# A change to a kernel

A Trainium2 kernel in raw Bass. Each change is traced through the code before it is run; then its result is given, and at the end why.

## The inputs

From the reference program:

~~~python
kernel_name = 'mk_seq_postln_d1_jaxref_r4_386a6e'
_drawn_inputs = setup_inputs
def setup_inputs(seed: int=0):
    np.random.seed(seed)
    _w = jnp.asarray
    def _L0_attn_setup():
        import jax, jax.numpy as jnp
        import numpy as np
        B, N, D = (2, 1024, 512)
        H, DH, W = (8, 128, 128)
        SCALE = 8.0
        def _l2norm(t):
            return t / jnp.maximum(jnp.linalg.norm(t, axis=-1, keepdims=True), 1e-12)
        key = jax.random.key(seed)
        ks = jax.random.split(key, 5)
        return {'x': jax.random.normal(ks[0], (B, N, D), jnp.float32), 'Wq': jax.random.normal(ks[1], (H * DH, D), jnp.float32) * 0.02, 'Wkv': jax.random.normal(ks[2], (2 * H * DH, D), jnp.float32) * 0.02, 'q_scale': jnp.ones((DH,), jnp.float32), 'k_scale': jnp.ones((DH,), jnp.float32), 'Wg': jax.random.normal(ks[3], (H, D), jnp.float32) * 0.02, 'bg': jnp.zeros((H,), jnp.float32), 'Wo': jax.random.normal(ks[4], (D, H * DH), jnp.float32) * 0.02}
    _L0_attn_in = _L0_attn_setup()
    def _L0_ffn_setup():
        import jax, jax.numpy as jnp
        import numpy as np
        B, S, DIM = (2, 512, 512)
        INTER = 256
        E = 8
        K = 2
        N_SHARED = 1
        ROUTE_SCALE = 1.0
        key = jax.random.key(seed)
        ks = jax.random.split(key, 8)
        s_in = 1.0 / np.sqrt(DIM)
        s_hid = 1.0 / np.sqrt(INTER)
        return {'x': jax.random.normal(ks[0], (B, S, DIM), dtype=jnp.float32), 'gate_w': jax.random.normal(ks[1], (E, DIM), dtype=jnp.float32) * s_in, 'w1': jax.random.normal(ks[2], (E, INTER, DIM), dtype=jnp.float32) * s_in, 'w2': jax.random.normal(ks[3], (E, DIM, INTER), dtype=jnp.float32) * s_hid, 'w3': jax.random.normal(ks[4], (E, INTER, DIM), dtype=jnp.float32) * s_in, 'ws1': jax.random.normal(ks[5], (N_SHARED * INTER, DIM), dtype=jnp.float32) * s_in, 'ws2': jax.random.normal(ks[6], (DIM, N_SHARED * INTER), dtype=jnp.float32) * s_hid, 'ws3': jax.random.normal(ks[7], (N_SHARED * INTER, DIM), dtype=jnp.float32) * s_in}
    _L0_ffn_in = _L0_ffn_setup()
    _d = {'L0_attn_x': _L0_attn_in['x'], 'L0_attn_Wq': _L0_attn_in['Wq'], 'L0_attn_Wkv': _L0_attn_in['Wkv'], 'L0_attn_q_scale': _L0_attn_in['q_scale'], 'L0_attn_k_scale': _L0_attn_in['k_scale'], 'L0_attn_Wg': _L0_attn_in['Wg'], 'L0_attn_bg': _L0_attn_in['bg'], 'L0_attn_Wo': _L0_attn_in['Wo'], 'L0_ffn_gate_w': _L0_ffn_in['gate_w'], 'L0_ffn_w1': _L0_ffn_in['w1'], 'L0_ffn_w2': _L0_ffn_in['w2'], 'L0_ffn_w3': _L0_ffn_in['w3'], 'L0_ffn_ws1': _L0_ffn_in['ws1'], 'L0_ffn_ws2': _L0_ffn_in['ws2'], 'L0_ffn_ws3': _L0_ffn_in['ws3']}
    _x0 = _d['L0_attn_x']
    _d['L0_attn_x'] = jax.random.normal(jax.random.fold_in(jax.random.key(seed), 1), (4, 1024, 512), dtype=_x0.dtype)
    del _x0
    return _d
def setup_inputs(seed=0):
    import zlib
    import numpy as np
    out = dict(_drawn_inputs(seed))
    spreads = {'L0_attn_q_scale': (1.0, 0.6), 'L0_attn_k_scale': (1.0, 0.6), 'L0_attn_bg': (0.0, 0.8)}
    factors = {'L0_attn_Wq': 2.705, 'L0_attn_Wg': 5.837}
    for name, (base, spread) in spreads.items():
        noise = np.random.default_rng([zlib.crc32(name.encode()), seed]).standard_normal(out[name].shape)
        drawn = base * np.exp(spread * noise) if base else spread * noise
        out[name] = jnp.asarray(drawn.astype(out[name].dtype))
    for name, factor in factors.items():
        out[name] = (out[name] * factor).astype(out[name].dtype)
    return out
~~~

## The kernel

This version passes the check below. Parts that the changes do not touch are left out, as marked.

~~~python
from contextlib import ExitStack
import concourse.bass as bass
from concourse import mybir
ALU = mybir.AluOpType
ACT = mybir.ActivationFunctionType
F32 = mybir.dt.float32
F32R = mybir.dt.float32r
BF16 = mybir.dt.bfloat16
U32 = mybir.dt.uint32
I32 = mybir.dt.int32
AX_X = mybir.AxisListType.X
P = 128
D = 512
DC = D // P
H = 8
T = 4096
NT = T // P
BLOCKS = 8
E = 8
I = 256
IC = I // P
EPS = 1e-5
BIG = 1e38
GRP = 512
HPG = GRP // P
# ... lines 26 to 32 stand in the diff
NQ = NX + NT
NCOL = 3 * H * P + H + E
DG = D + E
NSC = 2 * NT
RS = 24
# ... lines 38 to 44 stand in the diff
            return ctx.enter_context(nc.semaphore(name))
        def sbuf(stack, name, shape, dt=F32):
            return stack.enter_context(nc.sbuf_tensor(name, shape, dt))
        bank = [ctx.enter_context(nc.psum_tensor(f"bank{i}", [P, GRP], F32)) for i in range(8)]
        psA, psS, psT, psO, psY = bank[0:2], bank[2:4], bank[4:6], bank[6], bank[7]
# ... lines 50 to 131 left out
        sb = ExitStack()
        s3 = ExitStack()
        zs = sbuf(s3, "zs", [P, NT - S1, D])
# ... lines 135 to 142 left out
        sbuf(s1, "to_the_low_parts", [P, E, DC, GRP])
        w13_f = [sbuf(s1, f"w13_f{e}", [P, DC, GRP]) for e in range(E)]
        s1.close()
        w13h = sbuf(sb, "w13h", [P, E, DC, GRP], F32R)
        w13l = sbuf(sb, "w13l", [P, E, DC, GRP], F32R)
        slot_t = sbuf(sb, "slot_t", [P, 2 * P])
        sh13h = sbuf(sb, "sh13h", [P, DC, GRP], F32R)
        bx = sbuf(sb, "bx", [P, 4, D])
        bh = sbuf(sb, "bh", [P, 2, DC, P], F32R)
        bl = sbuf(sb, "bl", [P, 2, DC, P], F32R)
        gg = sbuf(sb, "gg", [P, 2, I])
        gTh = sbuf(sb, "gTh", [P, 2, IC, P], F32R)
        sh2h = sbuf(sb, "sh2h", [P, IC, GRP], F32R)
        eo = sbuf(sb, "eo", [P, 2, D])
        s2 = ExitStack()
        sh2_raw = sbuf(s2, "sh2_raw", [P, IC, GRP])
        s2.close()
        sh2l = sbuf(sb, "sh2l", [P, IC, GRP], F32R)
# ... lines 161 to 167 stand in the diff
        dst_u = sbuf(sb, "dst_u", [P, NX], U32)
        slot_f = sbuf(sb, "slot_f", [P, 2, NX])
        slot_w = sbuf(sb, "slot_w", [P, NX])
        expert_of = sbuf(sb, "expert_of", [P, NX], I32)
        ones_e = sbuf(sb, "ones_e", [P, E])
        jp = sbuf(sb, "jp", [P, E])
        small = sbuf(sb, "small", [P, 6, E])
        small_i = sbuf(sb, "small_i", [P, 2, E], I32)
        blk_f = sbuf(sb, "blk_f", [P, E])
        blk_u = sbuf(sb, "blk_u", [P, E], U32)
        idxc = sbuf(sb, "idxc", [P, E, 1], U32)
        dstc = sbuf(sb, "dstc", [P, E, 1], U32)
        sbuf(sb, "to_the_shared_low_part", [P, 3 * H * P // 2 - NX * (E + 7) - 14 * E])
        sh13l = sbuf(sb, "sh13l", [P, DC, GRP], F32R)
        gTl = sbuf(sb, "gTl", [P, 2, IC, P], F32R)
        sbuf(sb, "to_the_end_of_xr", [P, 2 * DG - 2 * IC * P])
        bx2 = sbuf(sb, "bx2", [P, 1, D])
        sb.close()
# ... lines 186 to 237 left out
        x2_out = [sem(f"x2_out{i}") for i in range(2)]
# ... lines 239 to 254 left out
        f_hi = sem("f_hi")
        f_lo = sem("f_lo")
# ... lines 257 to 267 left out
        dstc_s = sem("dstc_s")
        tx_s = sem("tx_s")
# ... lines 270 to 274 left out
        tg_s = sem("tg_s")
        gt_s = sem("gt_s")
# ... lines 277 to 284 stand in the diff
        gab_s = sem("gab_s")
        y_s = sem("y_s")
# ... lines 287 to 295 left out
        PROJ = ["q0", "k0", "q1", "k1", "v0", "v1", "v2"]
        QKV_COLS = {"q0": 0, "k0": H * P, "q1": GRP, "k1": H * P + GRP, "v0": 2 * H * P, "v1": 2 * H * P + GRP,
                    "v2": 2 * H * P + GRP + GRP // 2}
        QKV_WIDTH = {"v1": GRP // 2, "v2": GRP // 2 + H + E}
        PROJ_QK = ["q0", "k0", "q1", "k1"]
        W_LOADS = ["q0", "k0", "q1", "k1", "v0", "v1"]
# ... lines 302 to 304 left out
        def in_steps(eng, step):
            for s in range(3 * G):
                step(s, s % G, group=((s - 4) // G if s >= 4 else None))
            with eng.Fori(3, NG) as i:
                for j in range(G):
                    step(G * i + j, j, middle=True, group=i - 2)
        def routed(g, k):
            return 2 + RS * g + k
        def settled(eng):
            eng.sem_inc(turns[eng.engine], 1)
        def stages(s, middle):
            return (middle or s < NT), (middle or 1 <= s <= NT), (middle or s >= 2)
        def kind(q):
            return None if q < 0 or q >= NQ else "ex" if S1 <= q < S1 + NX else "sh"
        def row(q, q0):
            return q - S1 if kind(q0) == "ex" else q if q0 < S1 else q - NX
        def interior(q):
            return S1 + 4 <= q < S1 + NX - 4
# ... lines 323 to 329 stand in the diff
            b = place(q0)
            return bx[:, b, :] if b < 4 else bx2[:, b - 4, :]
        def landed(q, q0):
            if kind(q0) == "ex":
                return bxg_in[place(q0)], 4 * (row(q, q0) - q0 % 4) + 16
            return bx_in[place(q0)], 16 * (row(q, q0) // 5 + 1)
        def place_free(q, q0):
# ... lines 337 to 360 stand in the diff
        assert sorted(ORDER) == list(range(PAIRS))
        assert all(c < EARLY or at >= 2 * c + 2 - S1 for c, at in zip(ORDER, AT))
        AFTER = range(PAIRS, PAIRS + 2)
        def pair_at(q0):
            return AT.index(q0 - FIRST) if q0 - FIRST in AT else None
        def z_of(n):
            c = ORDER[n]
            return ga[:, n % 4, :, :] if c < EARLY else zs[:, 2 * c - S1:2 * c - S1 + 2, :]
# ... lines 369 to 371 left out
        def _(sp):
            sp.dma_start(xt[:, 0, :, :], xT[:, 0:P].rearrange("(c p) n -> p c n", p=P)).then_inc(xt_in[0], 16)
            for n in range(NW):
                if n >= 6:
                    sp.wait_ge(w_lo, n - 5)
                if n < 6:
                    c0 = [0, H * P, GRP, H * P + GRP, 2 * H * P, 2 * H * P + GRP][n]
# ... lines 379 to 382 left out
            def weights(e):
                src = w13T[e, :, :].rearrange("(c p) n -> p c n", p=P)
                sp.dma_start(w13_f[e][:, :, :], src).then_inc(w13_in[e], 16)
            def load(q, q0):
                sp.dma_start(rows_of(q0), x2_d[row(q, q0) * P:(row(q, q0) + 1) * P, :]).then_inc(bx_in[place(q0)], 16)
            def store_rows(w, par):
                sp.wait_ge(x2_s, w + 1)
                settled(sp)
                for dst in (x2_d, eo_d):
                    sp.dma_start(dst[bass.ds(w * P, P), :], xr[:, par, 0:D]).then_inc(x2_out[par], 16)
                sp.dma_start(eo_d[bass.ds(w * P + T, P), :], zero_d).then_inc(zero_out, 16)
            def step(s, j, middle=False, group=None):
                par = j % 2
                proj_on, attn_on, out_on = stages(s, middle)
                if middle or s + 1 < NT:
                    if middle or s >= 1:
                        sp.wait_ge(x_lo, s)
                        settled(sp)
                    sp.dma_start(xt[:, 1 - par, :, :],
                                 xT[:, bass.ds((s + 1) * P, P)].rearrange("(c p) n -> p c n", p=P))\
# ... lines 403 to 409 stand in the diff
                if middle or s >= 2:
                    sp.wait_ge(x2_out[par], 32 * (s // 2) if not middle else 16 * (s - par))
                    settled(sp)
                sp.dma_start(xr[:, par, 0:D], x[bass.ds(s * P, P), :]).then_inc(xr_in[par], 16)
                if not middle and s == 0:
                    sp.dma_start(wo_n[:, :, :], wo.rearrange("(c p) k -> p c k", p=P)).then_inc(wo_n_in, 16)
                if not middle and s == 1:
                    sp.wait_ge(kv_clear, 2)
                    sp.dma_start(zero_d.rearrange("p (h d) -> p h d", d=P), kTh[:, 1, 0:HPG, :].bitcast(F32)).then_inc(zero_in, 16)
                if not middle and s == 2:
                    sp.wait_ge(wog_s, 1)
                    sp.dma_start(sh_raw[:, :, :], w13T[E, :, :].rearrange("(c p) n -> p c n", p=P)).then_inc(sh_in, 16)
            in_steps(sp, step)
            sp.wait_ge(proj, 7 * NT)
            sp.wait_ge(x_lo, NT + 1)
            sp.wait_ge(ss_s, 4 * NT)
            for q in range(3):
                load(q, q)
            weights(0)
            sp.wait_ge(sim_s, 4 * NT)
            sp.dma_start(sh2_raw[:, :, :], w2T[E, :, :].rearrange("(c p) n -> p c n", p=P)).then_inc(sh2_in, 16)
# ... lines 431 to 436 stand in the diff
            def load_second(q, q0):
                b = q0 % 2
                if q0 >= S1 + 2:
                    sp.wait_ge(w2_lo, row(q, q0) - 1)
                    settled(sp)
                e = nc.values_load(expert_of[0:1, bass.ds(row(q, q0), 1)], engines=[mybir.EngineType.SP], min_val=0,
                                   max_val=E - 1, skip_runtime_bounds_check_because="it is a count cut off at E - 1")
                sp.dma_start(w2_raw[:, b, :, :],
                             w2T[bass.ds(e, 1), :, :].rearrange("a (c p) n -> p (a c) n", p=P)).then_inc(w2_in[b], 16)
            def load_pair(n):
# ... lines 447 to 449 left out
                for dst, src in ((ga, eo_d), (gb, eo_d[T:2 * T, :])):
                    sp.dma_start(dst[:, b, :, :],
# ... lines 452 to 463 left out
            def step(q, q0):
                par = q0 % 2
                if q0 + 1 == S1:
                    sp.wait_ge(experts_s, 1)
                if kind(q0 + 1) == "ex":
                    load_second(q + 1, q0 + 1)
                for k in ((5, 6) if q0 == 3 else (q0 + 3,)):
# ... lines 471 to 482 stand in the diff
                if pair_at(q0) is not None:
                    combine(pair_at(q0))
            tile_steps(sp, step)
            for n in AFTER:
                combine(n)
            for q in o_out:
                sp.wait_ge(q, 16 * NT // 2)
        @block.gpsimd
        def _(pool):
# ... lines 492 to 501 left out
            pool.memset(empty[:, :, 0], float(2 * T)).then_inc(tok0, 1)
# ... lines 503 to 511 left out
            pool.affine_select(out=ident[:, :], in_=ident[:, :], compare_op=ALU.not_equal, fill=1.0, base=0,
                               pattern=[[-1, P]], channel_multiplier=1).then_inc(consts, 1)
            pool.affine_select(out=mask[:, 1, :], in_=mask[:, 1, :], compare_op=ALU.is_ge, fill=BIG, base=0,
                               pattern=[[-1, P]], channel_multiplier=1).then_inc(consts, 1)
            pool.affine_select(out=mask[:, 0, :], in_=mask[:, 0, :], compare_op=ALU.is_ge, fill=BIG, base=0,
                               pattern=[[1, P]], channel_multiplier=-1).then_inc(consts, 1)
            for i in range(0, NT // 2, BLOCKS // 2):
                pool.memset(flag[:, i:i + 1], BIG).then_inc(consts, 1)
            def group_constants():
                pool.iota(rec[:, :, :, 0], pattern=[[P, G], [T, 2]], base=0, channel_multiplier=1,
                          allow_small_or_imprecise_dtypes=True).then_inc(rec_id, 1)
                pool.iota(rec_last[:, :, :, 0], pattern=[[P, G], [T, 2]], base=T - G * P, channel_multiplier=1,
# ... lines 524 to 526 left out
                pool.iota(rev[:, :], pattern=[[-1, E]], base=E, channel_multiplier=0,
                          allow_small_or_imprecise_dtypes=True).then_inc(route_const, 1)
                pool.iota(e_base[:, :], pattern=[[T, E]], base=0, channel_multiplier=0,
                          allow_small_or_imprecise_dtypes=True).then_inc(route_const, 1)
                pool.iota(carry[:, :], pattern=[[T, E]], base=0, channel_multiplier=0,
                          allow_small_or_imprecise_dtypes=True).then_inc(route_const, 1)
                pool.wait_ge(route_const, 6)
                pool.affine_select(out=tri[:, :], in_=tri[:, :], compare_op=ALU.is_ge, fill=0.0, base=-1,
                                   pattern=[[1, P]], channel_multiplier=-1).then_inc(route_const, 1)
            def table_constants():
                pool.wait_ge(wo_s, 2 * NT)
                pool.iota(jx[:, :, :], pattern=[[1, NX], [0, E]], base=0, channel_multiplier=0,
                          allow_small_or_imprecise_dtypes=True).then_inc(b_const, 1)
# ... lines 540 to 546 stand in the diff
            def scatter_records(g, tiles):
                last = isinstance(g, int) and g == NG - 1
                slots, records = (slot_last, rec_last) if last else (slot_u, rec)
# ... lines 550 to 553 left out
                for t in tiles:
                    for k in range(2):
                        pool.indirect_dma_start(out=slot_d,
                                                out_offset=bass.IndirectOffsetOnAxis(slots[:, k, t:t + 1], 0),
                                                in_=records[:, t, k, :], in_offset=None).then_inc(scat, 16)
            def next_ids(g):
                pool.wait_ge(scat, 32 * G * (g + 1))
                settled(pool)
                pool.tensor_scalar(rec[:, :, :, 0], rec[:, :, :, 0], float(G * P), None, ALU.add).then_inc(rec_id, 1)
# ... lines 563 to 576 left out
            def step(s, j, middle=False, group=None):
                par = j % 2
                proj_on, attn_on, out_on = stages(s, middle)
                power(4 * s, first=(not middle and s == 0))
                if out_on:
                    row_power(s - 2)
                power(4 * s + 1)
                if attn_on:
                    normalise(s - 1, 0)
                power(4 * s + 2)
                if attn_on:
                    normalise(s - 1, 1)
                power(4 * s + 3)
                if middle or s + 1 < NT:
                    split_x(s + 1, 1 - par, first=(not middle and s == 0))
                if not middle and s == 1:
                    group_constants()
                if j == 0 and middle:
                    next_ids(group - 1)
                if j == 1 and group is not None:
                    if not middle:
                        pool.wait_ge(tok_zero, 16)
                    scatter_records(group, range(G))
            in_steps(pool, step)
            pool.wait_ge(f_hi, 1)
# ... lines 602 to 604 left out
            normalise(NT - 1, 1)
            next_ids(NG - 3)
            row_power(NT - 1)
# ... lines 608 to 612 left out
            pool.indirect_dma_start(out=slot_t[0:NX, :], out_offset=None, in_=slot_d.rearrange("(r c) a -> r (c a)", c=P),
                                    in_offset=bass.IndirectOffsetOnAxis(blk_u[0:NX, 0:1], 0)).then_inc(tok_in, 16)
            def gather(q, q0):
# ... lines 616 to 618 left out
                pool.tensor_copy(idxc[:, b, :], idx_u[:, bass.ds(row(q, q0), 1)]).then_inc(idxc_s, 1)
                pool.wait_ge(idxc_s, row(q, q0) + 1)
                settled(pool)
# ... lines 622 to 642 stand in the diff
                pool.tensor_tensor(ga[:, b, :, :], ga[:, b, :, :], gb[:, b, :, :], ALU.add).then_inc(gab_s, 1)
            def pair_power(n):
                b = n % 2
# ... lines 646 to 648 left out
                pool.tensor_scalar(rs2[:, b, :], mv2[:, b, :, 1], EPS, None, ALU.add).then_inc(fve, 1)
# ... lines 650 to 654 left out
            def step(q, q0):
                if kind(q0 + 3) == "ex":
                    if q0 + 3 == S1:
                        pool.wait_ge(idx_s, 1)
# ... lines 659 to 664 stand in the diff
                    add_pair(0)
                if pair_at(q0) is not None:
                    n = pair_at(q0)
                    if n + 1 < PAIRS:
                        add_pair(n + 1)
                    pair_power(n)
            tile_steps(pool, step)
        @block.scalar
        def _(act):
# ... lines 674 to 678 left out
            def weight_high(n):
                act.wait_ge(w_in[n % 6], 16 * (n // 6 + 1))
                if n < 6:
                    c0 = QKV_COLS[W_LOADS[n]]
                    dst = wh[:, :, c0:c0 + GRP]
                else:
                    act.wait_ge(w_lo, 6)
                    dst = woh[:, (n - 6) * HPG:(n - 5) * HPG, 0:D]
                act.activation(dst, stage[n % 6], ACT.Copy).then_inc(w_hi, 1)
# ... lines 688 to 691 left out
            act.activation(wh[:, :, 3 * H * P + H:NCOL], wgs[:, 1, :, :], ACT.Copy).then_inc(wg_split, 1)
            weight_high(1)
            def weight_hi(e, chunks=slice(0, DC)):
                act.wait_ge(w13_in[e], 16)
                act.activation(w13h[:, e, chunks, :], w13_f[e][:, chunks, :], ACT.Copy).then_inc(f_hi, 1)
            def split_b(q, q0):
                par = q0 % 2
                act.wait_ge(tx_s, q + 1)
                if q0 >= 2:
                    act.wait_ge(h_s, q - 1)
                act.activation(bh[:, par, :, :], bank[par][:, :], ACT.Copy).then_inc(bx_hi, 1)
# ... lines 703 to 707 left out
            def heads_T(u, g, par, middle):
# ... lines 709 to 718 left out
                act.activation(kTh[:, par, g * HPG:(g + 1) * HPG, :], psT[1][:, :], ACT.Copy).then_inc(qk_hi, 1)
# ... lines 720 to 725 left out
            def p_T(u, g, first):
                for b in range(2):
# ... lines 728 to 730 left out
                    act.activation(pT[:, 2 * b:2 * b + 2, :], psT[b][:, :], ACT.Copy).then_inc(ptev, 1)
            def o_high(u, g, first):
# ... lines 733 to 735 left out
                act.activation(oh[:, g * HPG:(g + 1) * HPG, :], psO[:, :], ACT.Copy).then_inc(o_hi, 1)
            def v_copy(s, g, par, wait):
# ... lines 738 to 740 left out
                if g == 0:
                    act.activation(vv[:, par, 0:HPG, :], psA[0][:, :], ACT.Copy).then_inc(v_s, 1)
# ... lines 743 to 745 left out
                act.activation(vv[:, par, HPG + 2:H, :], psY[:, 0:GRP // 2], ACT.Copy).then_inc(v_s, 1)
# ... lines 747 to 754 left out
            def step(s, j, middle=False, group=None):
                par = j % 2
                proj_on, attn_on, out_on = stages(s, middle)
                u, w = s - 1, s - 2
                first = not middle and s == 0
                u_first = not middle and s == 1
                squares(s, 0, 4 * s, first=first)
                if first:
                    for n in (2, 3, 4):
                        weight_high(n)
                        squares(0, n - 1, n - 1)
                    for n in (5, 6, 7):
                        weight_high(n)
                    v_copy(0, 0, 0, False)
                if attn_on:
                    if u_first:
                        act.wait_ge(tok_zero, 16)
                    heads_T(u, 0, 1 - par, middle)
                    gate_exp(u, u_first)
                    heads_T(u, 1, 1 - par, middle)
                if j == 0 and group is not None:
                    route_exp(group)
                if attn_on:
                    exps(u, 0)
                if not first:
                    squares(s, 1, 4 * s + 1)
                    squares(s, 2, 4 * s + 2)
                if attn_on:
                    exps(u, 1)
                if not first:
                    squares(s, 3, 4 * s + 3)
                if u_first:
                    act.wait_ge(wog_s, 1)
                    act.activation(woh[:, :, D:DG], psO[:, 0:H * E].rearrange("p (h e) -> p h e", e=E), ACT.Copy)\
                       .then_inc(wog_hi, 1)
                if attn_on:
                    p_T(u, 0, u_first)
                    o_high(u, 0, u_first)
                if not first:
                    v_copy(s, 0, par, attn_on)
                if attn_on:
                    p_T(u, 1, False)
                    o_high(u, 1, u_first)
                v_copy(s, 1, par, attn_on)
            in_steps(act, step)
            def turned(q, q0):
                par = q0 % 2
                act.wait_ge(tg_s, q + 1)
                if q0 >= 2:
                    act.wait_ge(eo_s, q - 1)
                act.activation(gTh[:, par, :, :], bank[4 + par][:, 0:I], ACT.Copy).then_inc(gt_s, 1)
            def silu(q, q0):
# ... lines 807 to 810 left out
                act.activation(gg[:, par, :], bank[2 + par][:, 0:I], ACT.Silu).then_inc(sil_s, 1)
            def second_hi(q, q0):
                par = q0 % 2
                act.wait_ge(w2_in[par], 8 * (row(q, q0) - par) + 16)
# ... lines 815 to 823 stand in the diff
            u = NT - 1
            heads_T(u, 0, u % 2, True)
            gate_exp(u, False)
            act.wait_ge(sh_in, 16)
            act.wait_ge(proj, 7 * NT)
            act.wait_ge(x_lo, NT + 1)
            act.activation(sh13h[:, :, :], sh_raw[:, :, :], ACT.Copy).then_inc(f_hi, 1)
# ... lines 831 to 844 left out
            turned(0, 0)
            split_b(3, 3)
# ... lines 847 to 852 stand in the diff
                    if n >= 2:
                        act.wait_ge(o_out[n % 2], 32 * (n // 2))
# ... lines 855 to 859 left out
            def step(q, q0):
                par = q0 % 2
                if q0 + 1 < NQ:
                    split_b(q + 1, q0 + 1)
# ... lines 864 to 889 stand in the diff
            for n in AFTER:
                combine(n)
        @block.tensor
        def _(pe):
            def turn_tokens(q, q0):
                par = q0 % 2
                pe.wait_ge(*landed(q, q0))
                if q0 >= 2:
                    pe.wait_ge(bx_lo, q - 1)
# ... lines 899 to 909 stand in the diff
                par = q0 % 2
                pe.wait_ge(bx_lo, q + 1)
                if q0 >= 2:
                    pe.wait_ge(g_s, q - 1)
# ... lines 914 to 924 stand in the diff
                for c in chunks:
                    for k, (a, b) in enumerate(((bh, hi), (bh, lo), (bl, hi))):
                        mm = pe.matmul(bank[2 + par][:, :], a[:, par, c, :], b[:, c, :], start=(c == 0 and k == 0),
                                       stop=(c == DC - 1 and k == 2))
                if DC - 1 in chunks:
                    mm.then_inc(h_s, 1)
            def turn_g(q, q0):
# ... lines 932 to 935 left out
                for m in range(IC):
                    mm = pe.transpose(bank[4 + par][:, m * P:(m + 1) * P], gg[:, par, m * P:(m + 1) * P], ident[:, :])
                mm.then_inc(tg_s, 1)
            def expert_out(q, q0):
                par = q0 % 2
                pe.wait_ge(gt_lo, q + 1)
                if q0 >= 2:
                    pe.wait_ge(*taken(q - 2, q0 - 2))
                if q0 == 0:
                    pe.wait_ge(sh2_lo, 1)
                if kind(q0) == "ex":
                    pe.wait_ge(w2_lo, row(q, q0) + 1)
# ... lines 948 to 954 left out
                mm.then_inc(eo_s, 1)
# ... lines 956 to 1079 left out
            def step(s, j, middle=False, group=None):
                par = j % 2
                proj_on, attn_on, out_on = stages(s, middle)
                u, w = s - 1, s - 2
                first = not middle and s == 0
                u_first = not middle and s == 1
                w_first = not middle and s == 2
                counted = group if j == 1 else None
                if u_first:
                    pe.wait_ge(consts, 8)
                if first:
                    sum_gate()
                project(s, "q0", par, first)
                if attn_on:
                    turn_qk(u, 0, u_first)
                if out_on:
                    project_out(w, w_first, group=counted)
                if attn_on:
                    scores(u, 0, u_first)
                    turn_qk(u, 1, u_first)
                project(s, "k0", par, first, s_out=out_on, group=counted)
                if attn_on:
                    scores(u, 1, u_first)
                project(s, "q1", par, first)
                project(s, "k1", par, first)
                if u_first:
                    gate_of_wo()
                if attn_on:
                    turn_p(u, 0)
                project(s, "v0", par, first)
                if attn_on:
                    values(u, 0, u_first)
                    turn_p(u, 1)
                project(s, "v1", par, first)
                project(s, "v2", par, first, s_out=out_on)
                if attn_on:
                    values(u, 1, u_first)
# ... lines 1117 to 1127 left out
            pe.wait_ge(masked, 8 * NT - 2)
            hidden(0, 0)
            turn_p(u, 0)
            pe.wait_ge(masked, 8 * NT)
# ... lines 1132 to 1139 left out
            pe.wait_ge(ptev, 4 * NT)
            turn_g(0, 0)
            pe.wait_ge(rt, routed(NG - 2, 17))
            pe.wait_ge(res_s, 2 * NT - 1)
# ... lines 1144 to 1146 left out
            pe.wait_ge(o_lo, 2 * NT)
            expert_out(0, 0)
            pe.wait_ge(res_s, 2 * NT)
            expert_out(1, 1)
            def step(q, q0):
                if q0 == SLOT_Q:
                    pe.wait_ge(tok_in, 16)
                    pe.wait_ge(gt_lo, q0 - 1)
                    rows = slot_t[0:NX, :].rearrange("j (p a) -> j p a", a=2)
                    for n in range(2):
                        pe.transpose(bank[4 + q0 % 2][:, I + n * NX:I + (n + 1) * NX], rows[:, :, n], ident[0:NX, 0:NX])\
                          .then_inc(tok_turned, 1)
                if q0 + 1 < NQ:
                    turn_tokens(q + 1, q0 + 1)
                turn_g(q - 1, q0 - 1)
                if q0 < NQ:
                    hidden(q, q0)
                if q0 == 3:
                    pe.wait_ge(gt_lo, 2)
                    count_choices(NG - 1, bank[4 + q0 % 2][:, I:GRP])
                expert_out(q - 1, q0 - 1)
            tile_steps(pe, step)
        @block.vector
        def _(dve):
            dve.memset(vv[:, 1, :, :], 0.0).then_inc(kv_clear, 1)
            def weight_low(n):
                dve.wait_ge(w_hi, n + 1)
                if n < 6:
                    c0 = QKV_COLS[W_LOADS[n]]
                    hi, lo = wh[:, :, c0:c0 + GRP], wl[:, :, c0:c0 + GRP]
                else:
                    hi, lo = (q[:, (n - 6) * HPG:(n - 5) * HPG, 0:D] for q in (woh, wol))
                dve.tensor_tensor(lo, stage[n % 6], hi.bitcast(F32), ALU.subtract).then_inc(w_lo, 1)
            dve.wait_ge(gate_sum, 1)
            dve.scalar_tensor_tensor(out=wgs[:, 1, :, :], in0=psO[:, 0:E].unsqueeze(1).to_broadcast([P, DC, E]),
                                     scalar=-1.0 / D, in1=wgs[:, 1, :, :], op0=ALU.mult, op1=ALU.add)\
# ... lines 1183 to 1185 left out
            for n, cols in enumerate((slice(3 * H * P, 3 * H * P + H), slice(3 * H * P + H, NCOL))):
                ins = dve.tensor_tensor(wl[:, :, cols], wgs[:, n, :, :], wh[:, :, cols].bitcast(F32), ALU.subtract)
            ins.then_inc(wg_split, 1)
            weight_low(1)
            dve.wait_ge(small_in, 48)
            dve.scalar_tensor_tensor(out=qks[:, :], in0=qks[:, :], scalar=-8.0, in1=ksc[:, :],
# ... lines 1192 to 1198 stand in the diff
            def split_b(q, q0):
                par = q0 % 2
                dve.wait_ge(bx_hi, q + 1)
                dve.tensor_tensor(bl[:, par, :, :].rearrange("p c n -> p (c n)"), bank[par][:, :],
                                  bh[:, par, :, :].rearrange("p c n -> p (c n)").bitcast(F32), ALU.subtract)\
                   .then_inc(bx_lo, 1)
            def sums(s, j, first=False):
# ... lines 1206 to 1209 left out
                dve.tensor_reduce(ssum[:, :], sq[:, :].rearrange("p (h d) -> p h d", d=P), AX_X, ALU.add)\
# ... lines 1211 to 1250 left out
            def gate_scale(u, g, first):
# ... lines 1252 to 1255 left out
                dve.scalar_tensor_tensor(out=gden[:, c], in0=ez[:, c], scalar=1.0, in1=esum[:, c],
                                         op0=ALU.add, op1=ALU.mult).then_inc(gden_s, 1)
# ... lines 1258 to 1266 left out
            def add_gate(s, par, first=False, early=False):
# ... lines 1268 to 1273 left out
                dve.tensor_copy(xr[:, par, D:DG], psY[:, GRP // 2 + H:GRP // 2 + H + E]).then_inc(z_read, 1)
# ... lines 1275 to 1288 left out
            def layernorm_stats(src, n, bn, m, v, prev):
# ... lines 1290 to 1296 left out
                dve.tensor_scalar(vareps[:, :], mv[:, 1:2], EPS, None, ALU.add).then_inc(v, 1)
# ... lines 1298 to 1311 left out
            def finish_rows(w, par, t):
# ... lines 1313 to 1316 left out
                dve.tensor_copy(logits[:, t, :], xr[:, par, D:DG]).then_inc(lg_read, 1)
# ... lines 1318 to 1361 left out
            def step(s, j, middle=False, group=None):
# ... lines 1363 to 1401 left out
                if u_first:
                    dve.wait_ge(wog_hi, 1)
                    dve.tensor_tensor(wol[:, :, D:DG], psO[:, 0:H * E].rearrange("p (h e) -> p h e", e=E),
                                      woh[:, :, D:DG].bitcast(F32), ALU.subtract).then_inc(wog_lo, 1)
# ... lines 1406 to 1421 left out
            in_steps(dve, step)
            def gate_hidden(q, q0):
                par = q0 % 2
                dve.wait_ge(sil_s, q + 1)
                dve.tensor_tensor(gg[:, par, :], bank[2 + par][:, I:2 * I], gg[:, par, :], ALU.mult).then_inc(g_s, 1)
            def turned_low(q, q0):
                par = q0 % 2
                dve.wait_ge(gt_s, q + 1)
                if q0 == 0:
                    dve.wait_ge(x2_out[0], 32 * NT // 2)
                if q0 >= 2:
                    dve.wait_ge(eo_s, q - 1)
                dve.tensor_tensor(gTl[:, par, :, :].rearrange("p c n -> p (c n)"), bank[4 + par][:, 0:I],
                                  gTh[:, par, :, :].rearrange("p c n -> p (c n)").bitcast(F32), ALU.subtract)\
                   .then_inc(gt_lo, 1)
            def second_low(q, q0):
                par = q0 % 2
# ... lines 1439 to 1450 stand in the diff
            heads_low(u, 1, u % 2, False)
            add_rows(u - 1, 0, 1)
# ... lines 1453 to 1469 left out
            route_rank(NG - 2, psA[1][:, DG - D // 2:], NG - 1)
# ... lines 1471 to 1475 left out
            route_shift(NG - 1, 18)
            split_b(3, 3)
# ... lines 1478 to 1485 stand in the diff
                ins.then_inc(rt, 1)
                dve.wait_ge(rt, tail[0])
            def place_blocks():
                dve.wait_ge(b_const, 4)
                then(dve.tensor_tensor(small[:, 0, :], carry[:, :], e_base[:, :], ALU.subtract))
                then(dve.tensor_scalar(small_i[:, 0, :], small[:, 0, :], float(P - 1), None, ALU.add))
                then(dve.tensor_scalar(small_i[:, 1, :], small_i[:, 0, :], 7, None, ALU.arith_shift_right))
                then(dve.tensor_copy(small[:, 1, :], small_i[:, 1, :]))
                then(dve.tensor_tensor_scan(small[:, 2, :], ones_e[:, :], small[:, 1, :], 0.0, ALU.mult, ALU.add))
                then(dve.tensor_scalar(small[:, 3, :], small[:, 1, :], -1.0, float(T // P), ALU.mult, ALU.add))
                then(dve.tensor_scalar(small[:, 4, :], small[:, 2, :], jp[:, 0:1], None, ALU.is_le))
                then(dve.tensor_tensor(small[:, 5, :], small[:, 4, :], small[:, 3, :], ALU.mult))
                then(dve.tensor_reduce(blk_f[:, 0:1], small[:, 5, :], AX_X, ALU.add))
                then(dve.tensor_tensor(blk_f[:, 1:2], blk_f[:, 0:1], jp[:, 0:1], ALU.add))
                dve.tensor_copy(blk_u[:, 0:1], blk_f[:, 1:2]).then_inc(blk_s, 1)
            def place_experts():
                then(dve.tensor_tensor(jx[:, :, :], jx[:, :, :], small[:, 2, :].unsqueeze(1).to_broadcast([P, NX, E]),
                                       ALU.is_ge))
                then(dve.tensor_reduce(slot_f[:, 0, :], jx[:, :, :], AX_X, ALU.add))
                dve.tensor_scalar(expert_of[:, :], slot_f[:, 0, :], float(E - 1), None, ALU.min).then_inc(experts_s, 1)
            def slot_contents():
# ... lines 1507 to 1517 left out
                dve.tensor_scalar(idx_u[:, :], slot_f[:, 0, :], float(T - 1), None, ALU.min).then_inc(idx_s, 1)
            def total(n):
# ... lines 1520 to 1522 left out
                if ORDER[n] >= EARLY:
                    dve.wait_ge(res_s2, 2 * ORDER[n] + 2)
                    dve.tensor_tensor(z, z, ga[:, n % 4, :, :], ALU.add).then_inc(y_s, 1)
# ... lines 1526 to 1538 left out
            def step(q, q0):
                if q0 == SLOT_Q:
                    slot_contents()
# ... lines 1542 to 1551 stand in the diff
                if q0 < NQ:
                    gate_hidden(q, q0)
                if q0 == 4:
# ... lines 1555 to 1564 stand in the diff
            for n in AFTER:
                combine(n)
_INS = ["x", "xT", "wqkvT", "woT", "wo", "wgT", "bg", "qs", "ks", "gateT", "w13T", "w2T"]
def kernel(**inputs):
# ... lines 1569 to 1573 left out
    x = a["L0_attn_x"].reshape(T, D)
# ... lines 1575 to 1577 left out
    laid = {
        "x": x,
        "xT": _np.pad(x.T, ((0, 0), (0, P))),
        "wqkvT": _np.concatenate([a["L0_attn_Wq"], a["L0_attn_Wkv"]], axis=0).T,
# ... lines 1582 to 1601 left out
~~~

## The check

Each version is built for the chip and then run in the instruction-level simulator with its race detector on. The run must end, and the outputs must be finite and agree with the reference within bounds. A version can fail by a data race, a semaphore race, a deadlock, NaN or inf, wrong values, a read of memory that it has not written, or a refusal by the build. The simulator fills memory that was never written with NaN and refuses most reads of bytes that still belong to an earlier tile.

## Change 1, to the kernel above

~~~diff
--- before.py
+++ after.py
@@ -26,7 +26,6 @@
 NX = (2 * T + E * (P - 1)) // P
 NX += NX % 2
 S1 = 12
-PEEL = 16
 G = 2
 NG = NT // G
 SLOTS = E * T + NX * P
@@ -38,7 +37,7 @@
 def block_kernel(nc, x, xT, wqkvT, woT, wo, wgT, bg, qs, ks, gateT, w13T, w2T, out):
     x2_d = nc.dram_tensor("x2_d", [T, D], F32, kind="Internal").ap()
     slot_d = nc.dram_tensor("slot_d", [SLOTS, 2], F32, kind="Internal").ap()
-    eo_d = nc.dram_tensor("eo_d", [2 * T + 2 * P, D], F32, kind="Internal").ap()
+    eo_d = nc.dram_tensor("eo_d", [2 * T + 4 * P, D], F32, kind="Internal").ap()
     zero_d = nc.dram_tensor("zero_d", [P, D], F32, kind="Internal").ap()
     with ExitStack() as ctx:
         def sem(name):
@@ -161,7 +160,7 @@
         w2_raw = sbuf(sb, "w2_raw", [P, 2, IC, GRP])
         w2h = sbuf(sb, "w2h", [P, 2, IC, GRP], F32R)
         w2l = sbuf(sb, "w2l", [P, 2, IC, GRP], F32R)
-        sbuf(sb, "to_the_tables", [P, IC, GRP])
+        eo_b = sbuf(sb, "eo_b", [P, 2, D])
         jx = sbuf(sb, "jx", [P, NX, E])
         jp128 = sbuf(sb, "jp128", [P, NX])
         idx_u = sbuf(sb, "idx_u", [P, NX], U32)
@@ -277,8 +276,8 @@
         eo_s = sem("eo_s")
         res_s2 = sem("res_s2")
         wres_s = sem("wres_s")
-        eo_out = [sem(f"eo_out{i}") for i in range(2)]
-        exo_out = [sem(f"exo_out{i}") for i in range(2)]
+        eo_out = [sem(f"eo_out{i}") for i in range(4)]
+        exo_out = [sem(f"exo_out{i}") for i in range(4)]
         g_in = [sem(f"g_in{i}") for i in range(4)]
         zero_in = sem("zero_in")
         zero_out = sem("zero_out")
@@ -323,7 +322,9 @@
         def taken(q, q0):
             return (res_s2 if kind(q0) == "sh" else wres_s), row(q, q0) + 1
         def stored(q, q0):
-            return (eo_out if kind(q0) == "sh" else exo_out)[q0 % 2], 8 * (row(q, q0) - q0 % 2) + 16
+            return (eo_out if kind(q0) == "sh" else exo_out)[q0 % 4], 4 * (row(q, q0) - q0 % 4) + 16
+        def result(q0):
+            return eo[:, q0 % 4, :] if q0 % 4 < 2 else eo_b[:, q0 % 4 - 2, :]
         def place(q0):
             return (q0 + 2) % 4 if kind(q0) == "ex" else row(q0, q0) % 5
         def rows_of(q0):
@@ -337,24 +338,20 @@
             if kind(q0) == "ex" and q0 >= S1 + 4:
                 return tx_s, q - 3
             before = max(p for p in range(q0) if place(p) == place(q0))
-            return (res_s2, row(before, before) + 1) if before < S1 else (tx_s, before + 1)
+            return tx_s, before + 1
         def tile_steps(eng, step):
-            for q in range(3, S1 + PEEL):
+            for q in range(3, S1 + 8):
                 step(q, q)
-            with eng.Fori((S1 + PEEL) // 4, (S1 + NX - 4) // 4) as i:
+            with eng.Fori((S1 + 8) // 4, (S1 + NX - 4) // 4) as i:
                 for k in range(4):
-                    step(4 * i + k, S1 + PEEL + k)
+                    step(4 * i + k, S1 + 8 + k)
             for q in range(S1 + NX - 4, NQ + 1):
                 step(q, q)
         PAIRS = NT // 2
         FIRST = S1 + NX
         SLOT_Q = S1 - 3
-        SPLIT_EARLY = 2
-        SPLIT_END = S1 + 2 * (E - SPLIT_EARLY)
-        LOW_EARLY = {6: (0, 0), 7: (0, 1), 8: (1, 0), 10: (1, 1)}
-        def part_at(q0):
-            n = q0 - S1
-            return (SPLIT_EARLY + n // 2, n % 2) if 0 <= n < 2 * (E - SPLIT_EARLY) else None
+        LOW_AT = 4
+        HIGH_AT = 3
         EARLY = S1 // 2
         ORDER = [6, 0, 7, 1, 8, 9, 2, 10, 3, 11, 4, 12, 5, 13, 14, 15]
         AT = [3, 4, 5, 6, 7, 8, 10, 11, 12, 13, 14, 15, 16, 17, 18, 20]
@@ -403,7 +400,7 @@
                       .then_inc(xt_in[1 - par], 16)
                 if not middle and s == 2:
                     sp.wait_ge(zero_in, 16)
-                    for k in range(2):
+                    for k in range(4):
                         sp.dma_start(eo_d[2 * T + k * P:2 * T + (k + 1) * P, :], zero_d).then_inc(zero_out, 16)
                 if out_on:
                     store_rows(s - 2, par)
@@ -431,6 +428,8 @@
             load(3, 3)
             store_rows(NT - 2, 0)
             weights(1)
+            weights(2)
+            weights(3)
             store_rows(NT - 1, 1)
             sp.wait_ge(wo_s, 2 * NT)
             load(4, 4)
@@ -471,12 +470,11 @@
                     if kind(k) == "sh":
                         sp.wait_ge(*place_free(k, k))
                         load(k, k)
-                if 3 <= q0 < 2 * E - 1 and q0 % 2:
-                    weights((q0 + 1) // 2)
+                if 3 <= q0 < E - 1:
+                    weights(q0 + 1)
                 if q0 == FIRST + 2:
-                    for i in range(2):
-                        sp.wait_ge(exo_out[i], 16 * NX // 2)
-                        sp.wait_ge(eo_out[i], 16 * S1 // 2)
+                    for i in range(4):
+                        sp.wait_ge(exo_out[i], 16 * NX // 4)
                     sp.wait_ge(h_s, FIRST)
                     load_pair(0)
                     load_pair(1)
@@ -540,7 +538,7 @@
                 pool.memset(ones_e[:, :], 1.0).then_inc(b_const, 1)
                 pool.iota(jp[:, :], pattern=[[0, E]], base=0, channel_multiplier=1,
                           allow_small_or_imprecise_dtypes=True).then_inc(b_const, 1)
-                pool.iota(jp128[:, :], pattern=[[0, NX // 2], [P, 2]], base=0, channel_multiplier=1,
+                pool.iota(jp128[:, :], pattern=[[0, NX // 4], [P, 4]], base=0, channel_multiplier=1,
                           allow_small_or_imprecise_dtypes=True).then_inc(b_const, 1)
             def slots_at(g):
                 return routed(g, RS - 2 if isinstance(g, int) and g == NG - 1 else RS)
@@ -622,21 +620,26 @@
                 pool.indirect_dma_start(out=bx[:, b, :], out_offset=None, in_=x2_d,
                                         in_offset=bass.IndirectOffsetOnAxis(idxc[:, b, :], 0)).then_inc(bxg_in[b], 16)
             def scatter_results(q, q0):
-                par = q0 % 2
-                if q0 >= S1 + 2:
-                    pool.wait_ge(*stored(q - 2, q0 - 2))
+                if q0 >= S1 + 4:
+                    pool.wait_ge(*stored(q - 4, q0 - 4))
                     settled(pool)
-                pool.tensor_copy(dstc[:, par, :], dst_u[:, bass.ds(row(q, q0), 1)]).then_inc(dstc_s, 1)
+                pool.tensor_copy(dstc[:, q0 % 4, :], dst_u[:, bass.ds(row(q, q0), 1)]).then_inc(dstc_s, 1)
                 pool.wait_ge(*taken(q, q0))
                 settled(pool)
                 pool.wait_ge(dstc_s, row(q, q0) + 1)
                 settled(pool)
                 if q0 == S1:
-                    pool.wait_ge(zero_out, 16 * (NT + 2))
+                    pool.wait_ge(zero_out, 16 * (NT + 4))
                     for i in eo_out:
-                        pool.wait_ge(i, 16 * S1 // 2)
-                pool.indirect_dma_start(out=eo_d, out_offset=bass.IndirectOffsetOnAxis(dstc[:, par, :], 0),
-                                        in_=eo[:, par, :], in_offset=None, compute_op=ALU.add).then_inc(exo_out[par], 16)
+                        pool.wait_ge(i, 16 * S1 // 4)
+                pool.indirect_dma_start(out=eo_d, out_offset=bass.IndirectOffsetOnAxis(dstc[:, q0 % 4, :], 0),
+                                        in_=result(q0), in_offset=None, compute_op=ALU.add).then_inc(exo_out[q0 % 4], 16)
+            def z_store(k, k0):
+                if k0 == 0:
+                    for i in x2_out:
+                        pool.wait_ge(i, 32 * NT // 2)
+                pool.wait_ge(*taken(k, k0))
+                pool.dma_start(eo_d[k * P:(k + 1) * P, :], result(k0), accum_op=ALU.add).then_inc(eo_out[k0 % 4], 16)
             def add_pair(n):
                 b = n % 4
                 pool.wait_ge(g_in[b], 32 * (n // 4) + 32)
@@ -659,6 +662,9 @@
                         for i in x2_out:
                             pool.wait_ge(i, 32 * NT // 2)
                     gather(q + 3, q0 + 3)
+                for k in ((0, 1) if q0 == 3 else (q0 - 2,)):
+                    if k < S1:
+                        z_store(k, k)
                 if kind(q0 - 1) == "ex":
                     scatter_results(q - 1, q0 - 1)
                 if q0 == FIRST + 2:
@@ -815,9 +821,12 @@
                 if q0 >= S1 + 2:
                     act.wait_ge(eo_s, q - 1)
                 act.activation(w2h[:, par, :, :], w2_raw[:, par, :, :], ACT.Copy).then_inc(w2_hi, 1)
-            def z_store(k, k0):
-                act.wait_ge(*taken(k, k0))
-                act.dma_start(eo_d[k * P:(k + 1) * P, :], eo[:, k0 % 2, :]).then_inc(eo_out[k0 % 2], 16)
+            def take_shared(q, q0):
+                act.wait_ge(eo_s, q + 1)
+                if 4 <= q0 < S1:
+                    act.wait_ge(*stored(q - 4, q0 - 4))
+                dst = result(q0) if q0 < S1 else zs[:, q0 - FIRST, :]
+                act.activation(dst, bank[6 + q0 % 2][:, :], ACT.Copy).then_inc(res_s2, 1)
             def shared_second():
                 act.wait_ge(sh2_in, 16)
                 act.activation(sh2h[:, :, :], sh2_raw[:, :, :], ACT.Copy).then_inc(sh2_hi, 1)
@@ -847,6 +856,8 @@
             turned(1, 1)
             silu(2, 2)
             route_exp(NG - 1)
+            take_shared(0, 0)
+            take_shared(1, 1)
             def normalise(n):
                 act.wait_ge(fnm, n + 1)
                 for k in range(2):
@@ -864,26 +875,17 @@
                 turned(q - 1, q0 - 1)
                 if kind(q0) == "ex":
                     second_hi(q, q0)
-                if 2 <= q0 - 2 < S1:
-                    z_store(q - 2, q0 - 2)
-                if q0 in (4, 6):
-                    weight_hi(q0 // 2 - 2)
-                if part_at(q0):
-                    e, half = part_at(q0)
-                    weight_hi(e, slice(half * DC // 2, (half + 1) * DC // 2))
+                if 0 <= q0 - HIGH_AT < E:
+                    weight_hi(q0 - HIGH_AT)
                 if q0 < NQ:
                     silu(q, q0)
                 if kind(q0 - 1) == "ex":
                     act.wait_ge(eo_s, q)
-                    act.wait_ge(*stored(q - 3, q0 - 3))
-                    act.activation(eo[:, 1 - par, :], bank[6 + 1 - par][:, :], ACT.Copy,
+                    act.wait_ge(*stored(q - 5, q0 - 5))
+                    act.activation(result(q0 - 1), bank[6 + 1 - par][:, :], ACT.Copy,
                                    scale=slot_w[:, bass.ds(row(q - 1, q0 - 1), 1)]).then_inc(wres_s, 1)
-                if q0 - 1 >= FIRST:
-                    act.wait_ge(eo_s, q)
-                    act.activation(zs[:, q0 - 1 - FIRST, :], bank[6 + 1 - par][:, :], ACT.Copy).then_inc(res_s2, 1)
-                if q0 == 3:
-                    for k in range(2):
-                        z_store(k, k)
+                if kind(q0 - 1) == "sh":
+                    take_shared(q - 1, q0 - 1)
                 if pair_at(q0) is not None:
                     combine(pair_at(q0))
             tile_steps(act, step)
@@ -899,11 +901,8 @@
                 for c in range(DC):
                     mm = pe.transpose(bank[par][:, c * P:(c + 1) * P], rows_of(q0)[:, c * P:(c + 1) * P], ident[:, :])
                 mm.then_inc(tx_s, 1)
-            def expert_at(j, checked=False):
+            def expert_at(j):
                 settled(pe)
-                if checked:
-                    return nc.values_load(expert_of[0:1, bass.ds(j, 1)], engines=[mybir.EngineType.PE], min_val=0,
-                                          max_val=E - 1)
                 return nc.values_load(expert_of[0:1, bass.ds(j, 1)], engines=[mybir.EngineType.PE], min_val=0,
                                       max_val=E - 1, skip_runtime_bounds_check_because="it is a count cut off at E - 1")
             def hidden(q, q0, chunks=range(DC)):
@@ -914,11 +913,10 @@
                 if q0 == 0:
                     pe.wait_ge(sh_lo, 1)
                 if q0 == S1:
+                    pe.wait_ge(f_lo, E)
                     pe.wait_ge(experts_s, 1)
                 if kind(q0) == "ex":
-                    e = expert_at(row(q, q0), checked=(q0 < SPLIT_END + 2))
-                    if q0 < SPLIT_END + 2:
-                        pe.wait_ge(f_lo, e + 1)
+                    e = expert_at(row(q, q0))
                     hi, lo = (w[:, bass.ds(e, 1), :, :].rearrange("p a c n -> p (a c) n") for w in (w13h, w13l))
                 else:
                     hi, lo = sh13h[:, :, :], sh13l[:, :, :]
@@ -1192,7 +1190,7 @@
                                      op0=ALU.mult, op1=ALU.mult).then_inc(qks_s, 1)
             def weight_lo(e, half):
                 c = slice(half * DC // 2, (half + 1) * DC // 2)
-                dve.wait_ge(f_hi, e + 2 if e < SPLIT_EARLY else 2 * e + half + 2 - SPLIT_EARLY)
+                dve.wait_ge(f_hi, e + 2)
                 ins = dve.tensor_tensor(w13l[:, e, c, :], w13_f[e][:, c, :], w13h[:, e, c, :].bitcast(F32), ALU.subtract)
                 if half == 1:
                     ins.then_inc(f_lo, 1)
@@ -1439,12 +1437,6 @@
                 dve.wait_ge(w2_hi, row(q, q0) + 1)
                 dve.tensor_tensor(w2l[:, par, :, :], w2_raw[:, par, :, :], w2h[:, par, :, :].bitcast(F32), ALU.subtract)\
                    .then_inc(w2_lo, 1)
-            def add_residual(q, q0):
-                par = q0 % 2
-                dve.wait_ge(eo_s, q + 1)
-                if q0 >= 2:
-                    dve.wait_ge(*stored(q - 2, q0 - 2))
-                dve.tensor_tensor(eo[:, par, :], bank[6 + par][:, :], rows_of(q0), ALU.add).then_inc(res_s2, 1)
             u = NT - 1
             heads_low(u, 0, u % 2, False)
             add_rows(u - 1, 0, 0)
@@ -1478,8 +1470,6 @@
             route_slots(NG - 2)
             gate_hidden(2, 2)
             route_choose(NG - 1, last=True)
-            add_residual(0, 0)
-            add_residual(1, 1)
             tail = [2 + RS * NG - 2]
             def then(ins):
                 tail[0] += 1
@@ -1542,10 +1532,8 @@
                 if q0 + 1 < NQ:
                     split_b(q + 1, q0 + 1)
                 turned_low(q - 1, q0 - 1)
-                if q0 in LOW_EARLY:
-                    weight_lo(*LOW_EARLY[q0])
-                if part_at(q0 - 1):
-                    weight_lo(*part_at(q0 - 1))
+                if 0 <= q0 - LOW_AT < E:
+                    weight_lo(q0 - LOW_AT, 0)
                 if q0 == 3:
                     route_rank(NG - 1, bank[4 + q0 % 2][:, I:], NG)
                     route_slots(NG - 1, 18, slot_last)
@@ -1555,10 +1543,10 @@
                     place_blocks()
                 if q0 == 5:
                     place_experts()
+                if 0 <= q0 - LOW_AT < E:
+                    weight_lo(q0 - LOW_AT, 1)
                 if kind(q0) == "ex":
                     second_low(q, q0)
-                if q0 - 1 < S1:
-                    add_residual(q - 1, q0 - 1)
                 if pair_at(q0) is not None:
                     combine(pair_at(q0))
             tile_steps(dve, step)
~~~

### Trace

1. The hunks, in order.
   - `PEEL` goes. `eo_d` grows from 2T+2P to 2T+4P rows.
   - The spacer `to_the_tables` becomes `eo_b`.
   - `eo_out` and `exo_out` go from 2 to 4 semaphores, and `stored` and the new `result` work modulo 4.
   - `place_free` always returns `tx_s`. The Fori starts at tile 20.
   - The weight split tables become `HIGH_AT` and `LOW_AT`.
   - SP zeroes four dump blocks, loads `w13_f[2]` and `w13_f[3]` before `store_rows(NT - 1, 1)`, and loads 4 to 7 in steps 3 to 6. It loses the final `eo_out` wait.
   - `jp128` gets period 4. `scatter_results` is four deep.
   - `z_store` moves to pool as an accumulating DMA.
   - Act gains `take_shared`. PE waits once for `f_lo` E and loses the checked load.
   - DVE loses `add_residual`, and `weight_lo` runs at steps 4 to 11.

2. Constants: NX = 9208 // 128 = 71, made 72. S1 = 12, FIRST = 84, NQ = 104. The peel covers 3..19; the Fori has i = 5..19, so q = 20..79; the rest is 80..104. 12, 72 and 20 are multiples of 4, so q and q0 agree modulo 4 in the loop. The bodies at q0 = 20..23 look back to 15 (`stored(q - 5, q0 - 5)`), which is "ex" row 3, and ahead to 26, also "ex". `weights`, `weight_hi` and `weight_lo` all end before 20. No printed line uses `interior`.

3. Space. The spacer was IC*GRP*4 = 4096 bytes and `eo_b` is 2*512*4 = 4096, so no address moves. `dstc` has E = 8 columns, so index `q0 % 4` fits.

4. Who owned the bytes of `eo_b`? The allocation list is left out. Its first writer is `take_shared(2, 2)` in act step 3, behind `eo_s` 3. PE issues `expert_out(2)` after `pe.wait_ge(res_s, 2 * NT)` for `expert_out(1)`, so attention and the last output projection are behind it. Only late routing or row state could still be live, and no printed line puts it there. This stays a small open risk.

5. Do the earlier weight loads hit live weights? `w13_f` starts E*DC*GRP*4 = 65536 bytes in, so `w13_f[e]` coincides with `w13l[:, e]`. Blocks 2 and 3 are bytes 81920 to 98304. A `wh` and a `wl` of DC*NCOL*4 = 49408 bytes each would end at 98816, and `woh` and `wol` (8*520*4 = 16640 each) would end at 132096, exactly where `slot_t` ends. That fit suggests blocks 0..3 lie over projection weights, guarded by `sp.wait_ge(proj, 7 * NT)`, and blocks 4..7 over output weights, guarded by `sp.wait_ge(wo_s, 2 * NT)`, which precedes step 3. The layout is inferred from sizes, but both waits precede the loads.

6. Weight conversion. `f_hi` is 1 after `sh13h`, then e+2 after `weight_hi(e)` in act step e+3. `weight_lo` waits for e+2 in DVE step e+4 and works in place after act's read. `f_lo` reaches 8 in DVE step 11. PE waits for E at q0 = 12, and nothing in DVE steps up to 11 needs PE step 12. `expert_of` is cut at E - 1 and `experts_s` is awaited, so the unchecked load stays in range.

7. Is the residual still added once? `store_rows` writes x2 to `eo_d` for every tile. The old store overwrote tiles 0..11 with shared + x2; the new one adds shared alone. Tiles 12..31 still keep shared in `zs[:, q0 - FIRST, :]`, indices 0..19, added by `total`. The sums agree.

8. Does that accumulate race with the x2 store? The Trainium skill's DMA page warns that an accumulating DMA beside another access of the same bytes loses writes. `z_store(0, 0)` waits for both `x2_out` at 32*NT//2 = 512, and each parity has 16 tiles at 32 = 512. Later calls follow in pool's order. The same page ties accumulation to SWDGE (GpSimd), which is where this is issued. The source and destination are both [128, 512] F32.

9. `z_store` against scatters. Pool does k = 0, 1 in step 3 and k = 11 in step 13, just before `scatter_results(12)`. That one waits for each `eo_out[i]` at 48: three stores of 16 each. `zero_out` gets NT + 4 increments of 16, matching. SP's dropped wait is implied: the last `exo_out` counts of 16*18 = 288 can only follow pool's `eo_out` waits.

10. Result slots. `take_shared(4)` waits for `stored(0)` = 16, and tile 8 waits for `stored(4)` = 32. Act step 13 writes slot 0 and waits for `stored(8)` = 4*8+16 = 48; step 16 waits for `stored(11)` = 4*(11-3)+16 = 48; step 17 waits for `exo_out[0]` 16. Step 20 waits for row 3: 16, and with q = 24 row 7: 32. Step 84 waits for row 67: 4*64+16 = 272, the 17th scatter on `exo_out[3]`. Could two DMAs share a semaphore in flight? `z_store(k + 4)` waits for `res_s2` k+5, which follows act's `stored(k)`; a scatter waits for `stored(q - 4)` itself. No wait can be met by the wrong DMA.

11. Dump rows. Up to four scatters are in flight. Real rows are distinct by token and choice. `jp128` gives p + 128*(row % 4), so the offset on 2T tops out at 511, inside 4P. The use of `jp128` in `slot_contents` is left out, but the period matches the depth. `dstc` is reused only after `stored(q - 4)`.

12. `rows_of` buffers. With `add_residual` gone only `turn_tokens` reads them, so `tx_s` before+1 suffices. Tile 5 waits for 1 and tile 6 for 2. Tile 12 (place 2, before 7) waits for 8. Tile 84 (before 80) waits for 81. Tile 86 (place 4, before 9) waits for 10.

13. Can pool's late start deadlock? The slot gather precedes `tile_steps(pool, step)` and presumably needs `blk_s` from DVE step 4. DVE step 4 needs act step 4 up to `silu(4)` and PE step 4. Act's takes of tiles 0..3 have no `stored` wait; the first is `take_shared(4)` in act step 5. So pool reaches `z_store(0)` without it. Next, pool step 9 waits for `idx_s` from DVE step 9, behind `gt_lo` 8, hence act step 8 and act step 7's take of tile 6, which needs `stored(2)` from pool step 4. Act step 12 needs `stored(7)` from pool step 9. No cycle.

14. Banks 6 and 7. PE waits for `taken(q - 2)` before writing. `res_s2` runs 1..12, then 13 onward from tile 84, matching row+1; `wres_s` is unchanged. Act's step order puts take(11) in step 12 and the first scaled copy in step 13. DVE no longer touches these banks in the tile steps. Act reads PSUM and writes SBUF, which is legal.

15. Weighing: every printed count, depth and order closes. The riskiest new access is act's write of `eo_b`, closed as far as printed by `pe.wait_ge(res_s, 2 * NT)` ahead of `eo_s` 3. Next is the accumulating store, closed by the `x2_out` waits at 512. The unseen allocation list is the remaining doubt, so the forecast is a pass.

Verdict before the run: it passes the check (chance of passing: 84 in 100).

### Result

The version passed the check. It also gave the right result on a Trainium2 chip.

## Why change 1 passed

A near version deadlocked:

~~~text
DeadlockException: Deadlock detected!
simulate(): machine quiescent with 6 timeline(s) still parked — deadlock:
  The program has branches, so an instruction said to be still to come may never run.
  Core 0: ACT is stuck at I-8685 (FusedRegOps, just before kernel.py:885): eo_out3 (Sem220) is 48 and must be >= 64. Everything found on this core that adds to it has run; PL I-1018 (DMACopy, kernel.py:642) is the last in program order.
[cut]
~~~

From that version to this one:

~~~diff
--- before.py
+++ after.py
@@ -341,9 +341,9 @@
             return tx_s, before + 1
         def tile_steps(eng, step):
-            for q in range(3, S1 + 4):
+            for q in range(3, S1 + 8):
                 step(q, q)
-            with eng.Fori((S1 + 4) // 4, (S1 + NX - 4) // 4) as i:
+            with eng.Fori((S1 + 8) // 4, (S1 + NX - 4) // 4) as i:
                 for k in range(4):
-                    step(4 * i + k, S1 + 4 + k)
+                    step(4 * i + k, S1 + 8 + k)
             for q in range(S1 + NX - 4, NQ + 1):
                 step(q, q)
~~~

The loop start is the place where this could most easily have broken. Act's step now runs `act.wait_ge(*stored(q - 5, q0 - 5))`. `stored` picks its semaphore from the trace-time `q0` but its count from the runtime `q`.

The near version started the Fori at `S1 + 4` = 16. Its first body slot has `q0 - 5` = 11, which is "sh", so every trip waits on `eo_out[3]` for 4*(q - 5 - 3) + 16. At q = 16 that is 48, and the shared stores of tiles 3, 7 and 11 supply it. At q = 20 it is 64, and no fourth store exists. The message says exactly this: "eo_out3 (Sem220) is 48 and must be >= 64", and everything found that adds to it has run.

Here `for q in range(3, S1 + 8):` peels tiles 3 to 19, and the body uses `q0` = 20 to 23. The earliest look-back is 15, which is "ex" row 3, so the wait names `exo_out[3]`: 16 at q = 20 and 32 at q = 24. Scatters in the loop keep feeding it.

The rule comes from the code: a body must be traced at a `q0` whose look-backs have the kind they have on every trip. The message confirms it.

The trace in hindsight. Step 2 decided it, with "look back to 15" found to be "ex" row 3. Step 10 gave the matching counts, 16 at step 20 and 32 at q = 24. Step 4 left the earlier owner of `eo_b`'s bytes open because the allocation list is left out; the simulator pass settles that for the checker, and the correct chip run shows no harm there. Step 5 inferred the weight layout from sizes, step 11 rested partly on the left-out `slot_contents`, and step 13 presumed the wait before the slot gather. The passing run raised no fault at any of these. Starting the loop at 16 was not tried in the trace.

To carry over. When a result ring deepens and a look-back grows (here to `q0 - 5`), check that the first rolled body's furthest look-back already falls in the same tile kind and semaphore family as on every later trip.
